# Rework of the last pair's tail: earlier inverses and spread, output chunk 3 of the last batch kept open in PSUM, stores moved between queues

A Trainium2 kernel in Tile, reviewed for correctness before it was run.

## The reference

~~~python
import numpy as np
import jax
import jax.numpy as jnp
def _softmax(x, axis=-1):
    return jax.nn.softmax(x, axis=axis)
def _gelu(x):
    return jax.nn.gelu(x, approximate=True)
def _silu(x):
    return jax.nn.silu(x)
def _sigmoid(x):
    return jax.nn.sigmoid(x)
def _layernorm(x, axis=-1, eps=1e-05):
    m = jnp.mean(x, axis=axis, keepdims=True)
    v = jnp.var(x, axis=axis, keepdims=True)
    return (x - m) / jnp.sqrt(v + eps)
def _scatter_add(tgt, idx, src, axis=0):
    return tgt.at[idx].add(src)
def _segment_sum(src, seg, n):
    return jax.ops.segment_sum(src, seg, n)
kernel_name = 'mk_cond_resid_d1_seqx_r2_c37050'
def setup_inputs(seed: int=0):
    np.random.seed(seed)
    _w = jnp.asarray
    def _rec_inputs():
        import jax
        import jax.numpy as jnp
        _rk = jax.random.key(seed)
        x = 7.22e-05 + 1 * jax.random.normal(jax.random.fold_in(_rk, 1), (8, 512, 1024), jnp.float32)
        _lenS = 512 - jax.random.randint(jax.random.fold_in(_rk, 7), (8,), 0, max(1, 512 // 4) + 1, jnp.int32)
        _lenS2 = 512 - jax.random.randint(jax.random.fold_in(_rk, 8), (8,), 0, max(1, 512 // 4) + 1, jnp.int32)
        cond_2048 = jax.random.bernoulli(jax.random.fold_in(_rk, 11), 0.5063, (8, 1024)).astype(jnp.float32)
        return (x, cond_2048)
    x, cond_2048 = _rec_inputs()
    def _L0_cond_setup():
        import jax, jax.numpy as jnp
        import numpy as np
        NH = 8
        NEG = -1e+30
        key = jax.random.key(seed)
        k1, k2, k3, k4 = jax.random.split(key, 4)
        B, D, T = (4, 512, 1024)
        x = jax.random.normal(k1, (B, D, T), dtype=jnp.float32)
        mask = jax.random.randint(k2, (B, T), 0, 2).astype(jnp.float32)
        lim = float(np.sqrt(6.0 / (D + D)))
        Wq = jax.random.uniform(k3, (D, D), dtype=jnp.float32, minval=-lim, maxval=lim)
        Wo = jax.random.uniform(k4, (D, D), dtype=jnp.float32, minval=-lim, maxval=lim)
        return {'x': x, 'mask': mask, 'Wq': Wq, 'Wo': Wo}
    _L0_cond_all = _L0_cond_setup()
    _L0_cond_in = {k: v for k, v in _L0_cond_all.items() if k in ('Wq', 'Wo')}
    del _L0_cond_all
    return {'x': x, 'cond_2048': cond_2048, 'L0_cond_Wq': _L0_cond_in['Wq'], 'L0_cond_Wo': _L0_cond_in['Wo']}
def reference(x, cond_2048, L0_cond_Wq, L0_cond_Wo):
    import jax
    import jax.numpy as jnp
    def _L0_cond_ref(x, mask, Wq, Wo):
        import jax, jax.numpy as jnp
        import numpy as np
        NH = 8
        NEG = -1e+30
        B, D, T = x.shape
        dk = D // NH
        scale = 1.0 / jnp.sqrt(jnp.asarray(dk, x.dtype))
        xt = jnp.transpose(x, (0, 2, 1))
        q = xt @ Wq.T
        qh = q.reshape(B, T, NH, dk).transpose(0, 2, 1, 3)
        scores = scale * jnp.einsum('bhqd,bhkd->bhqk', qh, qh)
        cmask = mask[:, None, None, :]
        rmask = mask[:, None, :, None]
        logits = (scores * cmask + (1.0 - cmask) * NEG) * rmask
        attn = jax.nn.softmax(logits, axis=-1)
        ctx = jnp.einsum('bhqk,bhkd->bhqd', attn, qh)
        ctx = ctx.transpose(0, 2, 1, 3).reshape(B, T, D)
        out = ctx @ Wo.T
        return jnp.transpose(out, (0, 2, 1))
    x = x + _L0_cond_ref(x, cond_2048, L0_cond_Wq, L0_cond_Wo)
    return x
_drawn_inputs = setup_inputs
def setup_inputs(seed=0):
    import zlib
    import numpy as np
    out = dict(_drawn_inputs(seed))
    spreads = {}
    factors = {}
    for name, (base, spread) in spreads.items():
        noise = np.random.default_rng([zlib.crc32(name.encode()), seed]).standard_normal(out[name].shape)
        drawn = base * np.exp(spread * noise) if base else spread * noise
        out[name] = jnp.asarray(drawn.astype(out[name].dtype))
    for name, factor in factors.items():
        out[name] = (out[name] * factor).astype(out[name].dtype)
    return out
~~~

## The kernel before

This version passed the check below.

Parts that the change does not touch are left out, as marked.

~~~python
import math
from collections import defaultdict, deque
from contextlib import ExitStack
import concourse.bass as bass
import concourse.tile as tile
from concourse import mybir
from concourse.masks import make_identity
from concourse._compat import with_exitstack
F32 = mybir.dt.float32
I32 = mybir.dt.int32
AF = mybir.ActivationFunctionType
ALU = mybir.AluOpType
AX = mybir.AxisListType
PSUM = bass.MemoryType.PSUM
DRAM = bass.MemoryType.DRAM
NH = 8
NEG = -1e30
BIG = 3.0e38
Q = 32
SHORT = 536
LONG = 576
TINY = 1e-26
@with_exitstack
def attention_of_all_tokens(ctx, tc, x, mask, out, ident, wqT, woT):
    nc = tc.nc
    B, D, T = x.shape
    P = 128
    DK = D // NH
    SCALE = 1.0 / math.sqrt(DK)
    ND = D // P
    NT = T // P
    NB = 512
    NN = T // NB
    G = NB // P
    A = P // Q
    sb = ctx.enter_context(tc.tile_pool(name="gsb", bufs=2))
    ps = ctx.enter_context(tc.tile_pool(name="gps", bufs=2, space=PSUM))
    dr = ctx.enter_context(tc.tile_pool(name="gdr", bufs=2, space=DRAM))
    def bank(name):
        return ps.tile([P, NB], F32, tag="t", name=name, bufs=4)
    xs, cqs, ncs, npens = {}, {}, {}, {}
    def load_batch(b):
        xs[b] = []
        for c in range(ND):
            xt = sb.tile([P, T], F32, tag="x", name=f"x_{b}_{c}", bufs=ND)
            nc.sync.dma_start(xt, x[b, c * P : (c + 1) * P, :])
            xs[b].append(xt)
    def load_mask(b):
        cq = sb.tile([P, NT], F32, tag="cq", name=f"cq_{b}")
        with nc.allow_non_contiguous_dma(reason="a column of the mask"):
            nc.sync.dma_start(cq, mask[b].rearrange("(t p) -> p t", p=P))
        n = sb.tile([P, NB], F32, tag="nc", name=f"nc_{b}")
# ... lines 53 to 58 left out
        npen = sb.tile([P, T], F32, tag="npen", name=f"npen_{b}")
# ... lines 60 to 63 left out
    def prep_tasks(b, pr):
        nm = f"{b}_{pr}"
        qT = sb.tile([P, T], F32, tag="qT", name=f"qT_{nm}", bufs=1)
        def project(n):
# ... lines 68 to 80 left out
            for h in range(2):
                rows = slice(h * DK, (h + 1) * DK)
                q2 = sb.tile([P, T], F32, tag="q2", name=f"q2_{nm}_{h}", bufs=3)
# ... lines 84 to 86 left out
                k2 = sb.tile([P, NB], F32, tag="k2", name=f"k2_{nm}_{h}", bufs=3)
                nc.gpsimd.tensor_tensor(k2, q2[:, 0:NB], ncs[b], ALU.mult)
                q2s[b, pr, h], k2s[b, pr, h] = q2, k2
        def values():
            v = sb.tile([P, T], F32, tag="v", name=f"v_{nm}", bufs=1)
# ... lines 92 to 94 left out
            vds[b, pr] = dr.tile([P, T], F32, tag="vd", name=f"vd_{nm}", bufs=3)
# ... lines 96 to 98 left out
    def spread(b, pr, h):
        if (b, pr) not in vds:
            return
        v4 = sb.tile([P, DK, T // Q], F32, tag="v4", name=f"v4_{b}_{pr}_{h}", bufs=2)
# ... lines 103 to 109 left out
    def scores(u):
# ... lines 111 to 113 left out
        s = ps.tile([P, T], F32, tag="s", name=f"s_{nm}")
# ... lines 115 to 123 left out
        if c == 0:
            sums[b, pr, h] = sb.tile([P, NT], F32, tag="sum", name=f"sum_{nm}")
            rs[b, pr, h] = sb.tile([P, T // Q, NT, Q], F32, tag="r", name=f"r_{nm}")
        e = sb.tile([P, T], F32, tag="e", name=f"e_{nm}", bufs=3)
        least = sb.tile([P, 1], F32, tag="least", name=f"least_{nm}", bufs=4)
# ... lines 129 to 140 left out
    def invert(head):
        ris[head] = sb.tile([P, NT], F32, tag="ri", name="ri_%d_%d_%d" % head)
        nc.vector.reciprocal(ris[head], sums.pop(head))
    def shares(head):
# ... lines 145 to 149 left out
        rt = sb.tile([NT, P], F32, tag="rt", name=f"rt_{nm}")
        nc.scalar.copy(rt, pt[:NT, :P])
        row = dr.tile([NT, P], F32, tag="row", name=f"row_{nm}")
        nc.sync.dma_start(row, rt)
        if h == 0:
            rbs[b, pr] = sb.tile([P, T], F32, tag="rb", name=f"rb_{nm}", bufs=1)
# ... lines 156 to 159 left out
    def attend(head, part):
# ... lines 161 to 180 left out
        if h == 0:
            tes[b, pr] = [
                sb.tile([P, NT, A, Q], F32, tag=f"te{m}", name=f"te{m}_{nm}", bufs=1)
                for m in range(2)
            ]
            cTs[b, pr] = [
                sb.tile([P, NB], F32, tag="cT", name=f"cT_{nm}_{n}", bufs=10) for n in range(NN)
# ... lines 188 to 207 left out
    def output(b, ec, n):
        nm = f"{b}_{ec}_{n}"
        cols = slice(n * NB, (n + 1) * NB)
        xr = sb.tile([P, NB], F32, tag="xr", name=f"xr_{nm}")
# ... lines 212 to 221 left out
        o = sb.tile([P, NB], F32, tag="o", name=f"o_{nm}")
# ... lines 223 to 270 left out
def attention_of_kept_tokens(ctx, tc, x, mask, wq, wo, out, ident, wqT, woT, verdict, flag):
    nc = tc.nc
    B, D, T = x.shape
    P = 128
    DK = D // NH
    SCALE = 1.0 / math.sqrt(DK)
    ND = D // P
    NT = T // P
    NB = 512
    NN = T // NB
    A = P // Q
    K = D // Q
    NQ = 4
    TA = T // A
    NC = -(-LONG // P)
    LAST = NC - 1
    LP = LAST * P
    W = NC * P
    QW = LP + DK
    E = NB // 2
    KK = K // 2
    XW = QW // 2
    HD = D // 2
    assert LP < SHORT < LONG == QW and DK == P // 2 and TA == NT * Q and KK * DK == D
    NK = KH = END = SH = SW = 0
    sizes, places = [], []
    heads = [slice(h * DK, (h + 1) * DK) for h in range(2)]
    def fit_to(n):
        nonlocal NK, KH, END, SH, SW
        NK, KH, END = n, n // 2, n - LP
        SH = Q if END <= Q else DK
        SW = SH * ND
        sizes[:] = [P] * LAST + [DK]
        places[:] = [slice(END + c * P, END + (c + 1) * P) for c in range(LAST)] + [slice(0, END)]
    sb = ctx.enter_context(tc.tile_pool(name="fsb", bufs=2))
    ps = ctx.enter_context(tc.tile_pool(name="fps", bufs=2, space=PSUM))
    dr = ctx.enter_context(tc.tile_pool(name="fdr", bufs=2, space=DRAM))
    keep = ctx.enter_context(tc.tile_pool(name="keep", bufs=1))
    meaning = keep.tile([P, P], F32, name="meaning")
    key = keep.tile([P, NC], F32, name="key")
    place = keep.tile([P, NC], F32, name="place")
    starts = keep.tile([P, NC], F32, name="starts")
    crossT = keep.tile([P, ND, D], F32, name="crossT")
    kept = keep.tile([P, B], F32, name="kept")
    origin = keep.tile([P, NT], I32, name="origin")
    block_origin = keep.tile([P, B, NT], I32, name="block_origin")
    pads = keep.tile([P, B, NC], F32, name="pads")
    pens = keep.tile([P, B, NC], F32, name="pens")
    blanks = keep.tile([P, B, NC], F32, name="blanks")
    low = keep.tile([P, 2, LAST], F32, name="low")
    lowest = keep.tile([P, DK], F32, name="lowest")
    sums = [keep.tile([P, 2, NC], F32, name=f"sums_{i}") for i in range(2)]
    ris = [keep.tile([P, Q], F32, name=f"ris_{i}") for i in range(2)]
    homes = [keep.tile([B * NT, P], F32, name=f"home_{i}") for i in range(2)]
    seen = {}
    ranks = dr.tile([B * NT, P], F32, name="ranks", bufs=1)
    places_of = dr.tile([B, T], F32, name="places_of", bufs=1)
    rows_of_x = [dr.tile([T + 1, D], F32, name=f"xd_{b}", bufs=1) for b in range(B)]
    def banks(name, tag="t"):
        return ps.tile([P, 2, NB], F32, tag=tag, name=name, bufs=2 if tag == "s" else 1)
# ... lines 331 to 334 left out
    def follow(mm, read):
        if read:
            tc.add_manual_dep(mm.ins, read, behind, reason="other row tiles' banks")
# ... lines 338 to 340 left out
    def by_quarters(t):
        return t.rearrange("(k f) (a t) -> a f k t", k=K, a=A)
    def parted(t):
        return t.rearrange("p (h k f) -> p k h f", h=2, f=Q)
    def whole_features(t):
        return t.rearrange("p (k h f) -> p k h f", h=2, f=Q)
    def plain(b):
# ... lines 348 to 357 left out
    def load_piece(b, i, queue=None):
        a, ks = piece(i)
        if i == 0:
            xs[b] = sb.tile([P, K, TA], F32, tag="x", name=f"x_{b}", bufs=2)
# ... lines 362 to 368 left out
    def turn_first(i, pt, x0):
# ... lines 370 to 375 left out
        for j in range(2):
            k = i + j
            tag = "oc" if k < 3 else "xin"
            xt = sb.tile([P, D], F32, tag=tag, name=f"xt_0_{k}", bufs=3 if k < 3 else NC)
            nc.scalar.copy(parted(xt), whole_features(pt[:, j, :]))
            nc.gpsimd.dma_start(rows_of_x[0][k * P : (k + 1) * P, :], xt)
    def turn(b, i):
        n = NT // NQ
        xt = sb.tile([P, n, D], F32, tag="xt", name=f"xt_{b}_{i}", bufs=2)
# ... lines 385 to 394 left out
    def add_features(b, i):
        if i == 0:
            xbars[b] = sb.tile([P, K], F32, tag="xbar", name=f"xbar_{b}")
        ks = slice(i * K // NQ, (i + 1) * K // NQ)
        nc.vector.tensor_reduce(xbars[b][:, ks], xs[b][:, ks, :], axis=AX.X, op=ALU.add)
    def place_ranks(b):
        rank = sb.tile([P, T], F32, tag="rank", name=f"rank_{b}", bufs=1)
        found = sb.tile([P, NC], F32, tag="found", name=f"found_{b}")
        if b:
            source = sb.tile([P, 2 * NC], I32, tag="source", name=f"source_{b}")
        else:
            source = keep.tile([P, NC], I32, name="source_0")
        searches[b] = rank, found, source
    def load_ranks(b, queue=None):
        place_ranks(b)
        (queue or nc.sync).dma_start(
# ... lines 411 to 413 left out
    def search(b, i):
        rank, found, source = searches[b]
        junk = sb.tile([P, T], F32, tag="junk", name=f"junk_{b}_{i}", bufs=1)
# ... lines 417 to 435 left out
    def gather(b, i):
        n = sizes[i]
        xin = xins[b, i] = sb.tile([P, D], F32, tag="xin", name=f"xin_{b}_{i}", bufs=NC)
# ... lines 439 to 459 left out
    def place_columns(b):
        if b not in xcs:
            if b:
                xcs[b] = sb.tile([P, KK, XW + 1], F32, tag="xc", name=f"xc_{b}", bufs=2)
            else:
                xcs[b] = sb.tile([P, ND, NK + 1], F32, tag="xc", name=f"xc_{b}", bufs=2)
# ... lines 466 to 491 left out
    def put_mean(b, pt):
        xc = place_columns(b)
        at = 384
        nc.tensor.matmul(pt[:, 1, at : at + K], meaning, xbars[b], start=True, stop=True)
        def end():
            means = pt[:, 1, at : at + K].rearrange("p (k h) -> p h k", h=2)
            for h in range(2):
# ... lines 499 to 502 left out
    def place_queries(pair):
        nm = "%d_%d" % pair
        qTs[pair] = sb.tile([P, QW + 1], F32, tag="qT", name=f"qT_{nm}", bufs=2)
# ... lines 506 to 508 left out
    def keep_mean(pair):
        qms[pair] = sb.tile([P, 1], F32, tag="qm", name="qm_%d_%d" % pair, bufs=4)
# ... lines 511 to 564 left out
    def turn_values(pair, pt):
        qT = qTs[pair]
        v = vs[pair] = sb.tile([P, NC, P], F32, tag="v", name="v_%d_%d" % pair, bufs=2)
        for i in range(LAST):
            for h in range(2):
                for c in range(2):
# ... lines 571 to 573 left out
                    )
        def end():
            copy = nc.vector.tensor_copy(
                v[:, :LAST, :].rearrange("p c (h d) -> p h c d", h=2),
# ... lines 578 to 581 left out
    def turn_last_values(pair, pt):
        qT, v = qTs[pair], vs[pair]
        for h in range(2):
            for c in range(2):
                flip(pt[heads[c], h, :DK], qT[heads[h], LP:QW], h)
        def end():
            copy = nc.vector.tensor_copy(
                v[:, LAST, :].rearrange("p (h d) -> p h d", h=2), pt[:, :, :DK]
# ... lines 590 to 593 left out
    def square(pair):
        sq = squares[pair] = sb.tile([P, NC, P], F32, tag="sq", name="sq_%d_%d" % pair, bufs=1)
        nc.scalar.activation(sq[:, :LAST, :], vs[pair][:, :LAST, :], AF.Square)
    def top_of(pair):
# ... lines 598 to 600 left out
        lengths = sb.tile([P, 2 * NC], F32, tag="len", name=f"len_{nm}")
# ... lines 602 to 607 left out
        tops[pair] = sb.tile([P, 1], F32, tag="top", name=f"top_{nm}")
        nc.vector.tensor_reduce(tops[pair], lengths, axis=AX.X, op=ALU.max)
    def bias_of(pair, pt):
# ... lines 611 to 617 left out
        m = sb.tile([P, 1], F32, tag="m", name=f"m_{nm}")
# ... lines 619 to 621 left out
        biases[pair] = sb.tile([P, NC], F32, tag="bias", name=f"bias_{nm}")
        nc.vector.tensor_scalar(biases[pair], pens[:, b, :], m, None, ALU.add)
    def blank_share(pair):
        b, pr = pair
        nm = f"{b}_{pr}"
        share = sb.tile([P, NC], F32, tag="share", name=f"share_{nm}")
# ... lines 628 to 632 left out
    def scores(pair, c):
        qT, nm = qTs[pair], "%d_%d_%d" % (*pair, c)
        acc = sums[pair[1] % 2]
        if c < LAST:
            e = sb.tile([P, 2, 2, KH], F32, tag="e", name=f"e_{nm}", bufs=4)
# ... lines 638 to 651 left out
        else:
            e = sb.tile([P, 2, KH], F32, tag="el", name=f"el_{nm}")
            s = banks(f"s_{nm}", "s")
            for h in range(2):
                for hf in range(2):
                    to = slice(hf * DK, (hf + 1) * DK)
                    nc.tensor.matmul(
                        s[to, h, :KH],
                        qT[heads[h], LP : LP + DK],
                        qT[heads[h], hf * KH : (hf + 1) * KH],
                        start=True,
# ... lines 663 to 665 left out
        for h in range(2):
# ... lines 667 to 674 left out
            if h == 0:
                reads["scores"] = act.ins.name
        es[pair, c] = e
    def weigh(pair, c, cross, read=None):
        v, e = vs[pair], es[pair, c]
        first = (pair, c) not in begun
        begun.add((pair, c))
        if c == 0 and first:
            avs[pair] = banks("av_%d_%d" % pair, "av")
        for r in range(2):
            rows = slice(r * DK, (r + 1) * DK)
            hf = r ^ cross
            for h in range(2):
                mm = nc.tensor.matmul(
                    avs[pair][heads[h], hf, :KH],
                    v[rows, c, heads[h]],
                    e[rows, h, hf, :] if c < LAST else e[rows, h, :],
                    start=(c == 0 and first),
                    stop=(c == LAST),
                )
                if r == h == 0:
                    follow(mm, read and reads[read])
    def weigh_behind(pair, before, c, read):
        cross = c in (2, 4)
        if c == 0:
            if before:
                weigh(before, LAST - 1, cross, read)
                weigh(before, LAST, cross)
        elif c == 1:
            weigh(pair, 0, cross)
# ... lines 705 to 707 left out
    def place_contexts(pair):
        cTs[pair] = sb.tile([P, NK], F32, tag="cT", name="cT_%d_%d" % pair, bufs=2 * ND)
        return cTs[pair]
    def by_halves(t):
        return t[:, :NK].rearrange("p (s k) -> p s k", s=2)
    def end_values(pair):
        copy = nc.scalar.copy(by_halves(place_contexts(pair)), avs.pop(pair)[:, :, :KH])
        reads["contexts"] = copy.ins.name
    def end_values_last(pair):
        cT, av = place_contexts(pair), avs.pop(pair)
# ... lines 718 to 721 left out
    def spread(pair, inv):
        rb = rbs[pair] = sb.tile([P, W], F32, tag="rb", name="rb_%d_%d" % pair)
        pt = banks("rb_%d" % pair[1])
        for i in range(NC):
            g, at = divmod(i, LAST)
            for h in range(2):
                nc.tensor.matmul(
                    pt[heads[h], g, at * P : (at + 1) * P],
                    inv[:, h, i : i + 1].to_broadcast([P, DK]),
                    ident,
                    start=True,
                    stop=True,
                )
        nc.scalar.copy(rb[:, LP:], pt[:, 1, :P])
        nc.scalar.copy(rb[:, :LP], pt[:, 0, :])
    def inverses(pair):
        b, pr = pair
        acc, ri = sums[pr % 2], ris[pr % 2]
        nc.vector.tensor_tensor(
            acc, acc, shares.pop(pair).unsqueeze(1).to_broadcast([P, 2, NC]), ALU.add
        )
        nc.vector.tensor_tensor(low, low, acc[:, :, :LAST], ALU.min)
        nc.vector.tensor_scalar(acc[:, :, :LAST], acc[:, :, :LAST], TINY, None, ALU.max)
        inv = ri[:, : 2 * NC].rearrange("p (h c) -> p h c", h=2)
        nc.vector.reciprocal(inv[:, :, :LAST], acc[:, :, :LAST])
        nc.vector.tensor_copy(inv[:, :, LAST], acc[:, :, LAST])
        return inv
    rows = {}
    def invert(pair):
        b, pr = pair
        inverses(pair)
        rt = sb.tile([P, Q], F32, tag="rt", name=f"rt_{b}_{pr}")
        nc.vector.transpose(rt, ris[pr % 2])
        row = rows[pair] = dr.tile([2, NC, A, Q], F32, tag="row", name=f"row_{b}_{pr}")
# ... lines 756 to 759 left out
    def load_inverses(pair):
        row = rows.pop(pair)
        rb = sb.tile([P, W], F32, tag="rb", name="rb_%d_%d" % pair)
        for h in range(2):
            nc.sync.dma_start(
                rb[h * DK : (h + 1) * DK, :],
                row[h].rearrange("c a j -> (c a j)").partition_broadcast(DK),
            )
        rbs[pair] = rb
    def sum_last(pair):
        rb = rbs[pair]
        end = rb[:, LP : LP + DK]
        nc.vector.tensor_tensor(end, end, rb[:, LP + DK : W], ALU.add)
        nc.vector.tensor_tensor(lowest, lowest, end, ALU.min)
        nc.vector.tensor_scalar(end, end, TINY, None, ALU.max)
        nc.vector.reciprocal(end, end)
    def contexts(pair):
        sum_last(pair)
        cT, rb = cTs[pair], rbs.pop(pair)
        nc.vector.tensor_tensor(cT, cT, rb[:, :NK], ALU.mult)
        nc.vector.tensor_copy(cT[:, NK - 1 : NK], qms.pop(pair))
    ods, gs, wholes, pos = {}, {}, {}, {}
    def place_outputs(b):
        if b not in ods:
            ods[b] = dr.tile([NK, D], F32, tag="od", name=f"od_{b}")
        return ods[b]
    def products(po, b, i, sweep, read=None):
        for pr in range(ND):
            for r in range(2):
                eb = r ^ sweep
                for c in range(2):
                    mm = nc.tensor.matmul(
                        po[heads[c], eb, :E],
                        cTs[b, pr][heads[r], i * P + c * DK : i * P + (c + 1) * DK],
                        woT[heads[r], pr, eb * E : (eb + 1) * E],
                        start=(sweep == 0 and pr == 0),
                        stop=(sweep == 1 and pr == ND - 1),
                    )
                    if sweep == 1 and pr == r == c == 0:
                        follow(mm, reads[read])
    def short_products(po, b, at):
        for pr in range(ND):
            for r in range(2):
                for j in range(P // SH):
                    nc.tensor.matmul(
                        po[j * SH : (j + 1) * SH, r, at : at + SW],
                        cTs[b, pr][heads[r], NK - SH : NK],
                        woT[heads[r], pr, j * SW : (j + 1) * SW],
# ... lines 808 to 810 left out
    def place_result(b, i):
        return sb.tile([P, D], F32, tag="oc", name=f"oc_{b}_{i}", bufs=3)
    def store_result(b, i, oc, queue):
        od = place_outputs(b)
        if i < LAST:
            queue.dma_start(od[places[i], :], oc)
            return
        for j in range(P // SH):
            rows = oc[(j + 1) * SH - END : (j + 1) * SH, :SW]
            if b < B - 1:
                queue.dma_start(od[places[i], j * SW : (j + 1) * SW], rows)
                continue
            for h in range(max(1, 2 * SW // D)):
                g, at = divmod(j * SW // Q + h * KK, KK)
                n = min(SW // Q, KK)
                queue.dma_start(
                    od[places[i], :].rearrange("n (k h f) -> n h k f", h=2, f=Q)[:, g, at : at + n],
                    rows[:, h * HD : h * HD + n * Q].rearrange("n (k f) -> n k f", f=Q),
                )
    def output(b, i, sweep, read=None):
        if sweep == 0:
            pos[b, i] = banks("po_%d_%d" % (b, i))
        products(pos[b, i], b, i, sweep, read)
        if sweep == 0:
            return
        oc = place_result(b, i)
        nc.scalar.copy(oc.rearrange("p (s e) -> p s e", s=2), pos.pop((b, i))[:, :, :E])
        store_result(b, i, oc, nc.gpsimd)
    def short_output(b, po, at):
        oc = place_result(b, LAST)
        half = sb.tile([P, E], F32, tag="short", name=f"short_{b}", bufs=1)
        nc.vector.tensor_copy(half[:, :SW], po[:, 0, at : at + SW])
        nc.vector.tensor_tensor(oc[:, :SW], half[:, :SW], po[:, 1, at : at + SW], ALU.add)
        store_result(b, LAST, oc, nc.gpsimd)
    partials = {}
    def whole_products(po, b, i, first, last):
        for pr in range(first, last):
# ... lines 848 to 850 left out
                at, n, w = NK - SH, SH, SW
            for j in range(P // n):
                nc.tensor.matmul(
                    po[j * n : (j + 1) * n, :w],
                    cTs[b, pr][:, at : at + n],
                    woT[:, pr, j * w : (j + 1) * w],
                    start=(pr == first),
                    stop=(pr == last - 1),
                )
    def whole_output(b, chunks):
        po = banks("po_%d_%d" % (b, chunks[0]))
        for j, i in enumerate(chunks):
            whole_products(po[:, j, :], b, i, 0, ND)
        for j, i in enumerate(chunks):
            n = D if i < LAST else SW
            oc = place_result(b, i)
            nc.scalar.copy(oc[:, :n], po[:, j, :n])
            store_result(b, i, oc, nc.gpsimd)
    def begin_outputs(b, chunks):
        po = banks("pa_%d_%d" % (b, chunks[0]))
        for j, i in enumerate(chunks):
            whole_products(po[:, j, :], b, i, 0, ND - 1)
        for j, i in enumerate(chunks):
            n = D if i < LAST else SW
            pa = sb.tile([P, D], F32, tag="xin", name=f"pa_{b}_{i}", bufs=NC)
            copy = nc.scalar.copy(pa[:, :n], po[:, j, :n])
            reads["partials"] = copy.ins.name
            partials[i] = pa
    def end_outputs(b, chunks, tag):
        po = banks("po_%d_%d" % (b, chunks[0]), tag)
        for j, i in enumerate(chunks):
            whole_products(po[:, j, :], b, i, ND - 1, ND)
        def end():
            for j, i in enumerate(chunks):
                oc = place_result(b, i)
                if i < LAST:
                    nc.vector.tensor_tensor(
                        whole_features(oc), parted(po[:, j, :]), parted(partials[i]), ALU.add
                    )
                else:
                    nc.vector.tensor_tensor(oc[:, :SW], po[:, j, :SW], partials[i][:, :SW], ALU.add)
                store_result(b, i, oc, nc.scalar)
        return end
    def load_rows(b, i):
        g = sb.tile([P, D], F32, tag="g", name=f"g_{b}_{i}", bufs=NT)
        nc.sync.dma_start(g, by_tokens(rows_of_x[b][:T, :])[:, i, :])
        gs[b, i] = g
    def finish_blocks(b, i):
        if i == 0:
            wholes[b] = sb.tile([P, K, TA], F32, tag="x", name=f"whole_{b}", bufs=2)
        nc.vector.transpose(
            in_blocks(wholes[b], b)[:, i].rearrange("p (k h) t -> p k h t", h=2),
            parted(gs.pop((b, i))),
        )
    def store_whole(b, i):
        a, ks = piece(i)
        (nc.sync, nc.scalar)[i % 2].dma_start(
            by_quarters(out[b])[a][:, ks, :], wholes[b][a * Q : (a + 1) * Q, ks, :]
        )
    def fetch_last(b):
        for i in range(NT):
            tag, bufs = ("xin", NC) if i < NC else ("g", NT)
            g = sb.tile([P, D], F32, tag=tag, name=f"g_{b}_{i}", bufs=bufs)
            most = min(NK, END + (i + 1) * P)
            nc.gpsimd.indirect_dma_start(
                out=g,
                out_offset=None,
# ... lines 918 to 921 left out
    def fetch(b, i):
        nc.gpsimd.indirect_dma_start(
            out=gs[b, i],
            out_offset=None,
# ... lines 926 to 930 left out
    def load_residual(r):
        t = sb.tile([P, ND, NK + 1], F32, tag="xc", name=f"residual_{r}", bufs=2)
        load_natural(B - 1, r, t[:, :, :NB])
        residual.append(t)
    def finish_tokens(b, i):
        r, at = divmod(i * P, NB)
        xr = residual[r][:, :, at : at + P]
        pt = banks(f"o_{b}_{i}", ("t", "av")[i % 2])
        o = pt[:, 0, :].rearrange("p (d t) -> p d t", d=ND)
        for d in range(ND):
# ... lines 941 to 944 left out
        )
    def issue_stores():
        for store in stores[1]:
            store()
# ... lines 949 to 951 left out
    def load_weights(w, nm, queue=None):
        weights[nm] = []
        for e in range(ND):
            t = sb.tile([P, D], F32, tag="g", name=f"{nm}_{e}", bufs=NT)
            (queue or nc.sync).dma_start(t, w[e * P : (e + 1) * P, :])
            weights[nm].append(t)
    def turn_weights(pt, first):
        for d in range(2):
            for e in range(ND):
                at = (first + d) * P
                nc.tensor.transpose(
                    pt[:, d, e * P : (e + 1) * P], weights["wq"][e][:, at : at + P], ident
                )
        nc.scalar.copy(wqT[:, first : first + 2, :], pt)
    def turn_outputs(d):
        pt = banks(f"wo_t{d}")
        for e in range(ND):
            for r in range(2):
# ... lines 970 to 977 left out
        for r in range(2):
            nc.scalar.copy(to[:, r], pt[:, r, :E].rearrange("p (e h f) -> p e h f", e=ND, h=2))
    def early():
        BC = B * NT
        mrow = keep.tile([BC, P], F32, name="mrow")
        nc.sync.dma_start(mrow, mask.rearrange("b (c p) -> (b c) p", p=P))
        given = keep.tile([BC, P], F32, name="given")
        rowed = seen["rowed"] = keep.tile([BC, P], F32, name="rowed")
        x0 = sb.tile([P, ND, T], F32, tag="x", name="x_0", bufs=2)
# ... lines 987 to 996 left out
        ones = keep.tile([P, P], F32, name="ones")
        nc.gpsimd.memset(ones, 1.0)
        upto = keep.tile([P, P], F32, name="upto")
        before = keep.tile([BC, B, NT], F32, name="before")
        same = keep.tile([BC, B], F32, name="same")
# ... lines 1002 to 1020 left out
        within = keep.tile([P, Q], F32, name="within")
# ... lines 1022 to 1031 left out
        seen["zero"] = keep.tile([1, D], F32, name="zero")
# ... lines 1033 to 1035 left out
        totals = keep.tile([BC, 2], F32, name="totals")
        spread = keep.tile([BC, 2, P], F32, name="spread")
        odd = keep.tile([BC, P], F32, name="odd")
# ... lines 1039 to 1046 left out
        mcol = keep.tile([P, BC], F32, name="mcol")
# ... lines 1048 to 1055 left out
        rank = keep.tile([BC, P], F32, name="rank_row")
# ... lines 1057 to 1059 left out
        most = keep.tile([P, 2], F32, name="most")
# ... lines 1061 to 1096 left out
        xbar = seen["xbar"] = keep.tile([P, ND], F32, name="xbar_0")
# ... lines 1098 to 1113 left out
    def rank_rows():
        BC = B * NT
        rowed = seen["rowed"]
        total = sb.tile([BC, 1], F32, tag="total", name="row_totals", bufs=1)
        nc.vector.tensor_reduce(total, rowed, axis=AX.X, op=ALU.add)
        wide = sb.tile([BC, P], F32, tag="junk", name="row_spread", bufs=1)
# ... lines 1120 to 1122 left out
        turned = sb.tile([P, BC], F32, tag="turned", name="row_turned", bufs=1)
# ... lines 1124 to 1132 left out
        rank = seen["rank"] = sb.tile([BC, P], F32, tag="rank_rows", name="rank_rows", bufs=1)
# ... lines 1134 to 1144 left out
    def load_places():
        placed = sb.tile([P, B + 1, NT], F32, tag="rt", name="placed")
# ... lines 1147 to 1154 left out
    def plan():
# ... lines 1156 to 1161 left out
        def begin_end(ahead, mean, short):
# ... lines 1163 to 1168 left out
            for end in ends:
                end()
            if short is not None:
                short_output(short, pt, P)
            top_of(ahead)
# ... lines 1174 to 1233 left out
        for b in range(B - 1):
            m = b + 2
            slots = [(m, i // NC, i % NC) for i in range(ND * NC)]
            if b < B - 2:
# ... lines 1238 to 1242 left out
                firsts, fetches = slots[4:12], slots[7:15]
                ends = [(2, 2), (2, 2), (2, 2), (3, 0), (3, 1), (3, 2), (3, 2), (3, 2)]
                if b == B - 3:
                    firsts, fetches = slots[:NT], [slots[7 + i // 2] for i in range(NT)]
                    ends = [(1, 4), (2, 0), (2, 0), (2, 1), (2, 1), (2, 2), (2, 2), (2, 3)]
                ends = [(m, *at) for at in ends]
                if b < B - 3:
                    sends = [(m, 3, 4), (m + 1, 0, 1), (m + 1, 0, 3), (m + 1, 1, 0)]
# ... lines 1251 to 1253 left out
            else:
                m = B - 1
                for i, at in enumerate([(1, 2), (1, 3), (1, 4), (2, 2)]):
                    chunks = (i,) if i < LAST - 1 else (LAST - 1, LAST)
                    put((m, *at), whole_output, b, chunks, rank=6 if at[1] == 4 else 13)
                firsts = [(2, 0), (2, 1), (2, 1), (2, 2), (2, 2), (2, 3), (2, 3), (2, 4)]
                firsts = [(m, *at) for at in firsts]
                fetches = [(2, 4)] * 2 + [(3, i // 2) for i in range(6)]
                fetches = [(m, *at) for at in fetches]
                ends = [(m, 3, 1 + i // 2) for i in range(NT)]
                sends = [(m, 3, 4)] * NT
            for i in range(NT):
                put(firsts[i], load_rows, b, i, rank=1)
                put(fetches[i], fetch, b, i, rank=3)
            for i, at in enumerate(ends):
                put(at, finish_blocks, b, i, rank=22)
            for i, at in enumerate(sends):
                put(at, store_whole, b, i, rank=4 if b < B - 2 else 30)
        last = B - 1
        put((last, 1, 3), load_residual, 0, rank=8)
        put((last, 2, 3), load_residual, 1, rank=8)
        put((last, 3, 2), begin_outputs, last, (0, LAST), rank=11)
        put((last, 3, 3), begin_outputs, last, (1, 2), rank=11)
        put((last, 3, 4), begin_outputs, last, (3,), rank=11)
        for d in range(ND):
            put((0, d // 2, 3 + d % 2), turn_outputs, d, rank=12)
        put((0, 1, 1), place_all, rank=1)
        put((0, 1, 3), load_places, rank=1)
        put((0, 2, 1), turn_places, rank=1)
        for b in range(2, B):
            put((0, 2, b % NC), end_rows, b, rank=2)
        return todo
    def late(n):
        fit_to(n)
        for d in (ods, pqs, pos, xcs, es, partials, reads):
            d.clear()
        begun.clear()
# ... lines 1291 to 1294 left out
        for i in range(2 * A):
            load_piece(1, i, nc.gpsimd)
        nc.vector.tensor_scalar(place[DK:P, :], place[DK:P, :], float(KH - DK), None, ALU.add)
        rank_rows()
        load_ranks(1)
        load_weights(wo, "wo", nc.gpsimd)
        place_columns(0)
        nc.vector.tensor_scalar(xcs[0][:, :, NK], seen["xbar"], 1.0 / T, None, ALU.mult)
        for i in range(NC):
            collect(i, banks(f"xc_0_{i}", ("av", "t")[i % 2]))
        for r in range(2):
            nc.sync.dma_start(crossT[heads[r], :, :], wqT[heads[1 - r], :, :])
        project_first(pairs[0])
        pt = banks("v_0_0", "s")
        turn_values(pairs[0], pt)()
        square(pairs[0])
        pt = banks("x_0_0", "s")
        turn_last_values(pairs[0], pt)()
        project(pairs[1], 0)
# ... lines 1314 to 1316 left out
        todo = plan()
        inv = None
        for p, pair in enumerate(pairs):
            b, pr = pair
            before = pairs[p - 1] if p else None
            second = pairs[p - 2] if p > 1 else None
            final = p + 1 == len(pairs)
            for c in range(NC):
                tasks = sorted(todo[b, pr, c], key=lambda t: t[0])
                def run(low, high):
                    for rank, task, args in tasks:
                        if low <= rank < high:
                            task(*args)
                run(-9, 0)
                scores(pair, c)
                run(0, 1)
                run(5, 10)
                read = "scores"
                if final and c > 2:
                    read = "partials"
                elif not final and c > 1 and (p or c > 2):
                    read = ("queries", "turned", "values")[c - 2]
                    if c == 3 and p in crossed:
                        read = "scores"
                weigh_behind(pair, before, c, read)
                if c == 0 and before:
                    end_values(before)
                    if final:
                        inv = inverses(before)
                    else:
                        invert(before)
                if c == 1 and before and not final:
                    load_inverses(before)
                run(1, 5)
                if c == 1:
                    keep_mean(pair)
                if c == 1 and second:
                    contexts(second)
                if final and c == 1:
                    spread(before, inv)
                    contexts(before)
                run(10, 99)
                issue_stores()
        last = pairs[-1]
        weigh_behind(None, last, 0, "partials")
        spread(last, inverses(last))
        sum_last(last)
        end_values_last(last)
        ends = [
            end_outputs(B - 1, chunks, tag)
            for chunks, tag in (((0, LAST), "t"), ((1, 2), "s"), ((3,), "s"))
        ]
        for end in ends:
            end()
        worst = sb.tile([P, 2], F32, tag="worst", name="worst")
        nc.vector.tensor_reduce(
            worst[:, 0:1], low.rearrange("p h c -> p (h c)"), axis=AX.X, op=ALU.min
        )
        nc.vector.tensor_reduce(worst[:, 1:2], lowest, axis=AX.X, op=ALU.min)
        nc.vector.tensor_tensor(worst[:, 0:1], worst[:, 0:1], worst[:, 1:2], ALU.min)
        pt = banks("worst_t", "av")
        nc.tensor.transpose(pt[:1, 0, :P], worst[:, 0:1], ident)
        one = sb.tile([1, 1], F32, tag="one", name="one")
# ... lines 1380 to 1383 left out
        for i in range(NT):
            finish_tokens(B - 1, i)
    return early, late
@with_exitstack
def turn_all_weights(ctx, tc, weights, ident):
    nc = tc.nc
    P, ND, D = weights[0][1].shape
    sb = ctx.enter_context(tc.tile_pool(name="wsb", bufs=2 * ND))
    ps = ctx.enter_context(tc.tile_pool(name="wps", bufs=2, space=PSUM))
    for k, (w, wT) in enumerate(weights):
        rows = []
        for e in range(ND):
            t = sb.tile([P, D], F32, tag="w", name=f"w_{k}_{e}")
            nc.sync.dma_start(t, w[e * P : (e + 1) * P, :])
            rows.append(t)
        for d in range(ND):
            pt = ps.tile([P, D], F32, tag="wt", name=f"wt_{k}_{d}")
            for e in range(ND):
                nc.tensor.transpose(
                    pt[:, e * P : (e + 1) * P], rows[e][:, d * P : (d + 1) * P], ident
                )
            nc.scalar.copy(wT[:, d, :], pt)
@with_exitstack
def kernel_body(
# ... lines 1408 to 1414 left out
):
    nc = tc.nc
    B, D, T = x.shape
    P = 128
    ND = D // P
    const = ctx.enter_context(tc.tile_pool(name="const", bufs=1))
    ident = const.tile([P, P], F32, name="ident")
    wqT = const.tile([P, ND, D], F32, name="wqT")
    woT = const.tile([P, ND, D], F32, name="woT")
    verdict = const.tile([P, 1], I32, name="verdict")
    flag = const.tile([1, 1], I32, name="flag")
# ... lines 1426 to 1443 left out
_INS = ['x', 'cond_2048', 'L0_cond_Wq', 'L0_cond_Wo']
_OUTS = [((8, 512, 1024), 'float32')]
def kernel(**inputs):
# ... lines 1447 to 1453 left out
    for name in _INS:
        a = _np.ascontiguousarray(inputs[name])
        arrays[f"in_{name}_dram"] = a
        args.append(nc.dram_tensor(f"in_{name}_dram", a.shape, _mybir.dt.from_np(a.dtype), kind="ExternalInput").ap())
    for i, (shape, dtype) in enumerate(_OUTS):
        dt = _mybir.dt.from_np(_np.dtype(dtype))
        args.append(nc.dram_tensor(f"out_{i}_dram", shape, dt, kind="ExternalOutput").ap())
# ... lines 1461 to 1466 left out
~~~

## The change

The change shortens the serial tail after the last head pair. The last pair's inverses and their spread move ahead of its final weighting. The partial output of chunk 3 stays in a free score bank, where the last pair's product is added to it directly, so it skips the trip through SBUF and the vector add. Some finishing work and stores of the batch before are placed later or on other queues, so that the scalar and gpsimd queues are free when the tail needs them.

~~~diff
--- before.py
+++ after.py
@@ -732,9 +732,10 @@
                     start=True,
                     stop=True,
                 )
         nc.scalar.copy(rb[:, LP:], pt[:, 1, :P])
-        nc.scalar.copy(rb[:, :LP], pt[:, 0, :])
+        copy = nc.scalar.copy(rb[:, :LP], pt[:, 0, :])
+        reads["spread"] = copy.ins.name
     def inverses(pair):
         b, pr = pair
         acc, ri = sums[pr % 2], ris[pr % 2]
         nc.vector.tensor_tensor(
@@ -853,9 +854,9 @@
                 nc.tensor.matmul(
                     po[j * n : (j + 1) * n, :w],
                     cTs[b, pr][:, at : at + n],
                     woT[:, pr, j * w : (j + 1) * w],
-                    start=(pr == first),
+                    start=(pr == first and not (i in partials and partials[i] is po)),
                     stop=(pr == last - 1),
                 )
     def whole_output(b, chunks):
         po = banks("po_%d_%d" % (b, chunks[0]))
@@ -864,19 +865,31 @@
         for j, i in enumerate(chunks):
             n = D if i < LAST else SW
             oc = place_result(b, i)
             nc.scalar.copy(oc[:, :n], po[:, j, :n])
-            store_result(b, i, oc, nc.gpsimd)
+            store_result(b, i, oc, nc.scalar)
     def begin_outputs(b, chunks):
         po = banks("pa_%d_%d" % (b, chunks[0]))
         for j, i in enumerate(chunks):
             whole_products(po[:, j, :], b, i, 0, ND - 1)
         for j, i in enumerate(chunks):
             n = D if i < LAST else SW
             pa = sb.tile([P, D], F32, tag="xin", name=f"pa_{b}_{i}", bufs=NC)
             copy = nc.scalar.copy(pa[:, :n], po[:, j, :n])
-            reads["partials"] = copy.ins.name
+            if j == 0:
+                reads["partials"] = copy.ins.name
             partials[i] = pa
+    def begin_last(b, i):
+        partials[i] = banks("pa_%d_%d" % (b, i), "s")[:, 0, :]
+        whole_products(partials[i], b, i, 0, ND - 1)
+    def end_last(b, i):
+        po = partials[i]
+        whole_products(po, b, i, ND - 1, ND)
+        def end():
+            xt = sb.tile([P, NT // NQ, D], F32, tag="xt", name=f"oc_{b}_{i}", bufs=2)
+            nc.scalar.copy(whole_features(xt[:, 0, :]), parted(po))
+            store_result(b, i, xt[:, 0, :], nc.scalar)
+        return end
     def end_outputs(b, chunks, tag):
         po = banks("po_%d_%d" % (b, chunks[0]), tag)
         for j, i in enumerate(chunks):
             whole_products(po[:, j, :], b, i, ND - 1, ND)
@@ -903,9 +916,10 @@
             parted(gs.pop((b, i))),
         )
     def store_whole(b, i):
         a, ks = piece(i)
-        (nc.sync, nc.scalar)[i % 2].dma_start(
+        queue = nc.scalar if i % 2 and b < B - 2 else nc.sync
+        queue.dma_start(
             by_quarters(out[b])[a][:, ks, :], wholes[b][a * Q : (a + 1) * Q, ks, :]
         )
     def fetch_last(b):
         for i in range(NT):
@@ -1259,9 +1273,9 @@
                 firsts = [(2, 0), (2, 1), (2, 1), (2, 2), (2, 2), (2, 3), (2, 3), (2, 4)]
                 firsts = [(m, *at) for at in firsts]
                 fetches = [(2, 4)] * 2 + [(3, i // 2) for i in range(6)]
                 fetches = [(m, *at) for at in fetches]
-                ends = [(m, 3, 1 + i // 2) for i in range(NT)]
+                ends = [(m, 3, (1, 2, 4, 4)[i // 2]) for i in range(NT)]
                 sends = [(m, 3, 4)] * NT
             for i in range(NT):
                 put(firsts[i], load_rows, b, i, rank=1)
                 put(fetches[i], fetch, b, i, rank=3)
@@ -1272,10 +1286,8 @@
         last = B - 1
         put((last, 1, 3), load_residual, 0, rank=8)
         put((last, 2, 3), load_residual, 1, rank=8)
         put((last, 3, 2), begin_outputs, last, (0, LAST), rank=11)
-        put((last, 3, 3), begin_outputs, last, (1, 2), rank=11)
-        put((last, 3, 4), begin_outputs, last, (3,), rank=11)
         for d in range(ND):
             put((0, d // 2, 3 + d % 2), turn_outputs, d, rank=12)
         put((0, 1, 1), place_all, rank=1)
         put((0, 1, 3), load_places, rank=1)
@@ -1330,8 +1342,18 @@
                 run(-9, 0)
                 scores(pair, c)
                 run(0, 1)
                 run(5, 10)
+                if final and c == LAST:
+                    begin_outputs(b, (1, 2))
+                    inv = inverses(pair)
+                    weigh_behind(pair, before, c, "partials")
+                    spread(pair, inv)
+                    run(1, 5)
+                    run(10, 99)
+                    begin_last(b, 3)
+                    issue_stores()
+                    continue
                 read = "scores"
                 if final and c > 2:
                     read = "partials"
                 elif not final and c > 1 and (p or c > 2):
@@ -1357,16 +1379,15 @@
                     contexts(before)
                 run(10, 99)
                 issue_stores()
         last = pairs[-1]
-        weigh_behind(None, last, 0, "partials")
-        spread(last, inverses(last))
+        weigh_behind(None, last, 0, "spread")
         sum_last(last)
         end_values_last(last)
         ends = [
-            end_outputs(B - 1, chunks, tag)
-            for chunks, tag in (((0, LAST), "t"), ((1, 2), "s"), ((3,), "s"))
+            end_outputs(B - 1, chunks, tag) for chunks, tag in (((0, LAST), "s"), ((1, 2), "t"))
         ]
+        ends.append(end_last(B - 1, 3))
         for end in ends:
             end()
         worst = sb.tile([P, 2], F32, tag="worst", name="worst")
         nc.vector.tensor_reduce(
~~~

## The check

The check is the build for the chip, then a run in the instruction-level simulator with its race detector on. The run must end, and the outputs must be finite and agree with the reference within bounds. The ways it can end:

A. it passes
B. a data race: two accesses to the same memory (SBUF, PSUM or DRAM) that nothing orders, a PSUM bank conflict among them
C. a semaphore race: a wait that different increments can meet, or an increment or clear that is not ordered with a wait and can change what the wait sees
D. deadlock or hang: instructions wait on each other for ever, whether the build finds the cycle, the simulator stops, or the run times out
E. NaN or inf turns up in an output or on the way
F. wrong values: finite, but they differ from the reference by more than the check allows
G. a read of memory that was never written or still holds another tile's data, or an access out of bounds
H. the build refuses the kernel: no space, an operand or instruction that the hardware rules do not allow, or a check of the builder such as low-precision accumulation
I. the chip stops the program with an error

## The review, before the run

**1. The accumulation group of chunk 3 (least trusted).** `whole_products` now uses `start=(pr == first and not (i in partials and partials[i] is po))`. The exception is meant for `end_last`, which continues a group that is already open.

`begin_last`, however, assigns `partials[i] = banks(...)[:, 0, :]` first and then calls `whole_products(partials[i], b, i, 0, ND - 1)`. Inside that call `i` is 3, `3 in partials` holds, and `partials[3] is po` is the same object. So `start` is False at pr = 0 as well.

`end_last` then runs pr = 3, also without start. None of the four matmuls into this bank opens the group.

**What the bank holds by then.** The tile takes an "s" slot, and the last user of either slot is a score tile. In the visible branch each score matmul writes `s[to, h, :KH]` with `start=True`, and the two values of `to` cover all 128 partitions. KH is 268 for SHORT and 288 for LONG.

The Trainium skill's PSUM page says that a matmul without the first flag adds where the written bit is set and overwrites where it is clear. Reads by ScalarE do not clear the bits. So columns 0 to KH-1 of bank 0 still carry bits and raw scores.

Chunk 3 therefore becomes scores plus output in those columns. Columns KH to 511 are overwritten correctly if the score matmul's start left their bits clear.

**Size of the error.** Wq gives q a variance near 1, so raw scores are about 8 off the diagonal and about 64 on it. They land in 128 rows of the last batch. `end_last` copies them to `xt`, `store_result` puts them in `od[places[3], :]`, and the final fetch brings them to `out`. They are finite and far beyond a plausible tolerance.

The simulator could instead refuse the accumulating read, since the bytes belong to the earlier score tile. That is the main alternative.

**2. Row-tile ordering in `av`.** `weigh` swaps banks between row tiles when `cross` changes.
- At c = 4 the first weigh follows `reads["partials"]`. That is now the j = 0 copy of `begin_outputs(b, (1, 2))`, whose matmuls come after the c = 3 weigh.
- After the loop the weigh follows `reads["spread"]`. That copy waits on full-row matmuls issued after the c = 4 weigh.

TensorE finishes matmuls in order, so both edges cover the earlier row tile. Safe.

**3. PSUM slots.** "t" has one buffer: `pa_(1,2)`, spread, then `po_(1,2)`, each evacuated before the next. "s" has two: chunk 3 holds one until its final copy, and `po_(0, LAST)` takes the other once the c = 4 exponentials have read it. "av" is released by `end_values_last`. No cycle found.

**4. Early inverses.** `inverses(pair)` follows `scores(pair, LAST)`, so `sums` is complete. It needs `shares[pair]`, and `blank_share` is placed in hidden plan lines. A placement at c = 4 with rank 1 to 4 or 10 and above would break the build, but this is unlikely. `sum_last` still runs after `spread` and before `end_values_last`.

**5. Inputs of the partials.** `contexts(before)` runs at c = 1 of the final pair, so `cTs` for pr 0 to 2 exists by c = 4. Safe.

**6. SBUF slots.** "xt" has the same [P, 2, D] shape as in `turn`, and only half 0 is written and read. "xin" now holds four partials instead of five. "oc" cycles through its three buffers with tracked releases. Safe.

**7. Layout.** `whole_features(xt[:, 0, :])` from `parted(po)` matches the permutation used in `end_outputs`. Safe.

**8. Other groups.** In `begin_outputs` the index is not yet in `partials`. In `end_outputs` `po[:, j, :]` is another object than the SBUF partial. Both get a real start. Safe.

**9. Plan and queues.** Fetches for blocks 4 to 7 are at (3,1) and (3,2), and their finishes are at (3,4) with rank 22, ahead of the stores with rank 30. DRAM tiles are tracked whichever queue stores them. Safe.

Chances: A 6, B 4, C 1, D 2, E 2, F 54, G 27, H 3, I 1.

Forecast: F.

## The result

The version read memory that it had not written, or went out of bounds.

~~~text
RuntimeError: Attempt to read data for psum tensor pa_7_3_9332 (id: 469) accessed memory that's potentially conflicting with
  - s_7_3_3_1_9255 (line 330, id: 465)
~~~

## The repair

A later version passed the same check. Against the failing version:

~~~diff
--- before.py
+++ after.py
@@ -838,31 +838,31 @@
         nc.scalar.copy(oc.rearrange("p (s e) -> p s e", s=2), pos.pop((b, i))[:, :, :E])
         store_result(b, i, oc, nc.gpsimd)
     def short_output(b, po, at):
         oc = place_result(b, LAST)
         half = sb.tile([P, E], F32, tag="short", name=f"short_{b}", bufs=1)
         nc.vector.tensor_copy(half[:, :SW], po[:, 0, at : at + SW])
         nc.vector.tensor_tensor(oc[:, :SW], half[:, :SW], po[:, 1, at : at + SW], ALU.add)
         store_result(b, LAST, oc, nc.gpsimd)
     partials = {}
-    def whole_products(po, b, i, first, last):
+    def whole_products(po, b, i, first, last, part=False):
         for pr in range(first, last):
             if i < LAST:
                 at, n, w = i * P, P, D
             else:
                 at, n, w = NK - SH, SH, SW
             for j in range(P // n):
                 nc.tensor.matmul(
                     po[j * n : (j + 1) * n, :w],
                     cTs[b, pr][:, at : at + n],
                     woT[:, pr, j * w : (j + 1) * w],
-                    start=(pr == first and not (i in partials and partials[i] is po)),
-                    stop=(pr == last - 1),
+                    start=(pr == (0 if part else first)),
+                    stop=(pr == (ND if part else last) - 1),
                 )
     def whole_output(b, chunks):
         po = banks("po_%d_%d" % (b, chunks[0]))
         for j, i in enumerate(chunks):
             whole_products(po[:, j, :], b, i, 0, ND)
         for j, i in enumerate(chunks):
             n = D if i < LAST else SW
             oc = place_result(b, i)
             nc.scalar.copy(oc[:, :n], po[:, j, :n])
@@ -874,22 +874,22 @@
         for j, i in enumerate(chunks):
             n = D if i < LAST else SW
             pa = sb.tile([P, D], F32, tag="xin", name=f"pa_{b}_{i}", bufs=NC)
             copy = nc.scalar.copy(pa[:, :n], po[:, j, :n])
             if j == 0:
                 reads["partials"] = copy.ins.name
             partials[i] = pa
     def begin_last(b, i):
         partials[i] = banks("pa_%d_%d" % (b, i), "s")[:, 0, :]
-        whole_products(partials[i], b, i, 0, ND - 1)
+        whole_products(partials[i], b, i, 0, ND - 1, True)
     def end_last(b, i):
         po = partials[i]
-        whole_products(po, b, i, ND - 1, ND)
+        whole_products(po, b, i, ND - 1, ND, True)
         def end():
             xt = sb.tile([P, NT // NQ, D], F32, tag="xt", name=f"oc_{b}_{i}", bufs=2)
             nc.scalar.copy(whole_features(xt[:, 0, :]), parted(po))
             store_result(b, i, xt[:, 0, :], nc.scalar)
         return end
     def end_outputs(b, chunks, tag):
         po = banks("po_%d_%d" % (b, chunks[0]), tag)
         for j, i in enumerate(chunks):
             whole_products(po[:, j, :], b, i, ND - 1, ND)
~~~

## Which parts matter

Each of these was run through the same check:

- only the part of the repair at lines 847 to 847 (from `def whole_products(po, b, i, first, last):`) of the failing version: read memory that it had not written, or went out of bounds, as before
- the repair without its part at lines 858 to 859 (from `start=(pr == first and not (i in partials and partials[i] is po)),`) of the failing version: read memory that it had not written, or went out of bounds, as before
- the repair without its part at lines 883 to 886 (from `whole_products(partials[i], b, i, 0, ND - 1)`) of the failing version: gave wrong values ("output 0 (8, 512, 1024): relative error 7.402e-02 (under 2e-2 is asked for); farthest at (7, 8, 858): -0.6034305095672607 for 2.9691786766052246")

## Why

**The fault.** Chunk 3's accumulation group is never opened. The start flag in `whole_products` became `start=(pr == first and not (i in partials and partials[i] is po))`. The exception suits `end_last`, which adds the last pair's product to sums already in the bank. `begin_last` meets the same exception because of the order of its two lines:

- `partials[i] = banks("pa_%d_%d" % (b, i), "s")[:, 0, :]` stores the bank first.
- `whole_products(partials[i], b, i, 0, ND - 1)` then passes that same object as `po`.

With `i` = 3, `3 in partials` and `partials[3] is po` are both true, so the bracket is false at pr = 0. ND is 512 / 128 = 4. `begin_last` issues pr 0, 1 and 2 and `end_last` issues pr 3, all without start. Chunk 3 is below LAST = 4, so each is one matmul over 128 partitions and 512 columns.

**How the message arises.** `begin_last(b, 3)` runs for the final pair at c == LAST, with b = 7, and its tile is named `pa_7_3`. It draws from tag "s", which has two buffers that earlier held score tiles.

The message names `s_7_3_3_1`, a score tile of pair (7, 3) at c = 3. That fits a two-slot rotation: c = 3 takes both slots, `s_7_3_4` takes one again, and `pa_7_3` takes the other. The rotation is inferred from the tile names.

A matmul without start adds where the written bit is set, so it reads its destination. The pr = 0 matmul is the first access to `pa_7_3`. It finds bytes that still belong to the score tile, and the simulator refuses the read.

The message does not name the instruction, but the runs narrow it down. The repaired version keeps the start-less matmul of `end_last` and passes, so continuing an opened group is not refused. The refusal therefore belongs to `begin_last`, whose first matmul in code order is pr = 0.

**The repair.** The identity test is replaced by an explicit argument `part`:

- The flag line becomes `start=(pr == (0 if part else first))`. With `part` true it is true at pr = 0 in `begin_last` and false at pr = 3 in `end_last`. This one start opens the group over the whole bank.
- The two calls pass `True`.
- The signature carries the argument.

The runs of parts agree:

- The signature alone leaves the same failure, since nothing uses the argument.
- Without the change to lines 858 to 859 the old test remains, and the failure is the same.
- Without the calls, `part` is False in both. `begin_last` starts at pr = 0, so the refused read is gone. But `end_last` starts again at pr = 3 and overwrites the sums of pr 0 to 2. The run ends with relative error 7.402e-02, farthest at an element of batch 7.

So this is a cure and not a silenced check: the one needed start is present and the second, harmful one is absent.

**Not involved.** The moved `inverses` and `spread`, the new `reads["spread"]` edge, the changed `ends`, and the stores moved between queues are unchanged in the passing version.

**Not settled.** The repair also drops the stop flag that `begin_last` set at pr = 2, leaving the one at pr = 3, through `stop=(pr == (ND if part else last) - 1)`. Start and stop were never run apart, so no run shows whether the stop change is needed. The Trainium skill's "PSUM — Partial Sum Buffer" page reports no observable effect of the last-matmul flag on hardware.

## On a chip

Yes, it would do harm: by the Trainium skill's "PSUM — Partial Sum Buffer" page, a matmul without the first flag adds onto old data where an earlier matmul left the written bit set, and no error is raised. Chunk 3 of the last batch would then silently include leftover scores in the columns that the score tile had written. This rests on that page and the printed code, which leaves out the score branch for c = 3; no chip run is shown.

## The review in hindsight

Step 1 named the cause exactly: the bank is stored in `partials` before the call, so "`start` is False at pr = 0 as well". The letter chosen was F, with G second at 27.

The step that went wrong is "They are finite and far beyond a plausible tolerance", which assumed that the adding matmul would run and deliver a sum. The review had already set out what decides against that. The matmul adds where bits are set, so it reads its destination, and it is the first access to a new tile in a slot last held by a score tile. A check on who owns the bytes stops at that instruction, before any output exists to compare. The review mentioned this refusal only as "the main alternative".

Its column count came from the c == LAST score branch, while the tile the tool names belongs to c = 3. This does not affect the diagnosis. The remaining steps hold: the other groups keep a real start, and the passing version leaves the moved spread, inverses and stores as they were.

## What to carry to other kernels

When an accumulation group is split over several calls, write out the start flag of every matmul in every call. Check that in each bank and 32-partition quadrant that the group writes, the first matmul carries it, and that no later start there falls while a sum is still open. Here each matmul covers all four quadrants, so one start serves. A flag derived from "is this bank already registered" depends on whether registration comes before or after the first call; an explicit argument does not. A start-less matmul also reads its destination where the written bit is set, so as the first access to a reused PSUM slot it is there a read of the earlier tile's data, which this simulator refuses before any values are compared. Dropping the start everywhere fails this way, and starting again in the second call discards the earlier sums, as the two kinds of failing run show.
